# A change to a kernel

A Trainium2 kernel in Tile for eight cores. Each change is traced through the code before it is run; then its result is given, and at the end why.

## The reference

~~~python
import numpy as np
import jax
import jax.numpy as jnp
def _softmax(x, axis=-1):
    return jax.nn.softmax(x, axis=axis)
def _gelu(x):
    return jax.nn.gelu(x, approximate=True)
def _silu(x):
    return jax.nn.silu(x)
def _sigmoid(x):
    return jax.nn.sigmoid(x)
def _layernorm(x, axis=-1, eps=1e-05):
    m = jnp.mean(x, axis=axis, keepdims=True)
    v = jnp.var(x, axis=axis, keepdims=True)
    return (x - m) / jnp.sqrt(v + eps)
def _scatter_add(tgt, idx, src, axis=0):
    return tgt.at[idx].add(src)
def _segment_sum(src, seg, n):
    return jax.ops.segment_sum(src, seg, n)
kernel_name = 'mk_metaformer_d1_conv_nchw512_r2_04bee0'
def setup_float32(seed: int=0):
    np.random.seed(seed)
    _w = jnp.asarray
    def _rec_inputs():
        import jax
        import jax.numpy as jnp
        _gk = jax.random.key(0)
        x = 1.508e-05 + 1 * jax.random.normal(jax.random.fold_in(_gk, 1), (8, 256, 64, 64), jnp.float32)
        return x
    x = _rec_inputs()
    def _L0_conv_setup():
        import jax, jax.numpy as jnp
        import numpy as np
        CHANNELS = [256, 128, 64, 32]
        key = jax.random.key(0)
        x = jax.random.normal(key, (8, 256, 64, 64), dtype=jnp.float32)
        return {'x': x, 'ind': 0}
    _L0_conv_all = _L0_conv_setup()
    _L0_conv_in = {k: v for k, v in _L0_conv_all.items() if k in ()}
    del _L0_conv_all
    def _L0_ffn_setup():
        import jax, jax.numpy as jnp
        import numpy as np
        MARK_AX, OP_ADD, OP_SUB = (0, 1, 2)
        ALU_LO, ALU_HI = (16, 32)
        AX_CARRY_LO, AX_CARRY_HI = (48, 32)
        OPCODE_BASE = 40
        OUTPUT_LO, OUTPUT_HI, CARRY = (64, 72, 80)
        NIB_A, NIB_B, OP_START = (0, 1, 10)
        RESULT, CARRY_OUT = (50, 101)
        GE_POS, GE_DIM = (8, 80)
        OPC_ADD, OPC_SUB = (25, 26)
        B, S, D = (8, 2048, 256)
        def _decode_nibble(x, base):
            return jnp.argmax(x[..., base:base + 16] > 0.5, axis=-1).astype(x.dtype)
        def _pipeline(h, W, b):
            for i in range(3):
                h = jnp.einsum('bspd,od->bspo', h, W[i]) + b[i]
                if i < 2:
                    h = jax.nn.relu(h)
            return h
        key = jax.random.key(0)
        kx, k1, k2, k3, k4 = jax.random.split(key, 5)
        x_bd = jax.random.uniform(kx, (B, S, D), dtype=jnp.float32)
        Wa = jax.random.normal(k1, (3, GE_DIM, GE_DIM), dtype=jnp.float32) * 0.05
        ba = jax.random.normal(k2, (3, GE_DIM), dtype=jnp.float32) * 0.05
        Ws = jax.random.normal(k3, (3, GE_DIM, GE_DIM), dtype=jnp.float32) * 0.05
        bs = jax.random.normal(k4, (3, GE_DIM), dtype=jnp.float32) * 0.05
        return {'x_bd': x_bd, 'Wa': Wa, 'ba': ba, 'Ws': Ws, 'bs': bs}
    _L0_ffn_all = _L0_ffn_setup()
    _L0_ffn_in = {k: v for k, v in _L0_ffn_all.items() if k in ('Wa', 'ba', 'Ws', 'bs')}
    del _L0_ffn_all
    return {'x': x, 'L0_ffn_Wa': _L0_ffn_in['Wa'], 'L0_ffn_ba': _L0_ffn_in['ba'], 'L0_ffn_Ws': _L0_ffn_in['Ws'], 'L0_ffn_bs': _L0_ffn_in['bs']}
def reference_float32(x, L0_ffn_Wa, L0_ffn_ba, L0_ffn_Ws, L0_ffn_bs):
    import jax
    import jax.numpy as jnp
    def _L0_conv_ref(x, ind):
        import jax, jax.numpy as jnp
        import numpy as np
        CHANNELS = [256, 128, 64, 32]
        C = CHANNELS[ind]
        assert x.shape[1] == C
        kernel = jnp.full((C, 1, 3, 3), 1.0 / 9.0, dtype=x.dtype)
        out = jax.lax.conv_general_dilated(x, kernel, window_strides=(1, 1), padding=((1, 1), (1, 1)), feature_group_count=C, dimension_numbers=('NCHW', 'OIHW', 'NCHW'))
        return out
    def _L0_ffn_ref(x_bd, Wa, ba, Ws, bs):
        import jax, jax.numpy as jnp
        import numpy as np
        MARK_AX, OP_ADD, OP_SUB = (0, 1, 2)
        ALU_LO, ALU_HI = (16, 32)
        AX_CARRY_LO, AX_CARRY_HI = (48, 32)
        OPCODE_BASE = 40
        OUTPUT_LO, OUTPUT_HI, CARRY = (64, 72, 80)
        NIB_A, NIB_B, OP_START = (0, 1, 10)
        RESULT, CARRY_OUT = (50, 101)
        GE_POS, GE_DIM = (8, 80)
        OPC_ADD, OPC_SUB = (25, 26)
        B, S, D = (8, 2048, 256)
        def _decode_nibble(x, base):
            return jnp.argmax(x[..., base:base + 16] > 0.5, axis=-1).astype(x.dtype)
        def _pipeline(h, W, b):
            for i in range(3):
                h = jnp.einsum('bspd,od->bspo', h, W[i]) + b[i]
                if i < 2:
                    h = jax.nn.relu(h)
            return h
        x = x_bd
        Bsz, seq, _ = x.shape
        x_ge = jnp.zeros((Bsz, seq, GE_POS, GE_DIM), dtype=x.dtype)
        x_ge = x_ge.at[..., 0, NIB_A].set(_decode_nibble(x, ALU_LO))
        x_ge = x_ge.at[..., 1, NIB_A].set(_decode_nibble(x, ALU_HI))
        x_ge = x_ge.at[..., 0, NIB_B].set(_decode_nibble(x, AX_CARRY_LO))
        x_ge = x_ge.at[..., 1, NIB_B].set(_decode_nibble(x, AX_CARRY_HI))
        x_ge = x_ge.at[..., :, OP_START + OPC_ADD].set(x[..., OPCODE_BASE + OPC_ADD][..., None])
        x_ge = x_ge.at[..., :, OP_START + OPC_SUB].set(x[..., OPCODE_BASE + OPC_SUB][..., None])
        mark = x[..., MARK_AX] > 0.5
        m_add = mark & (x[..., OP_ADD] > 0.5)
        m_sub = mark & ~(x[..., OP_ADD] > 0.5) & (x[..., OP_SUB] > 0.5)
        active = (m_add | m_sub).astype(x.dtype)
        y_add = _pipeline(x_ge, Wa, ba)
        y_sub = _pipeline(x_ge, Ws, bs)
        y = jnp.where(m_add[..., None, None], y_add, jnp.where(m_sub[..., None, None], y_sub, x_ge))
        res_lo = jnp.clip(jnp.round(y[..., 0, RESULT]), 0, 15).astype(jnp.int32)
        res_hi = jnp.clip(jnp.round(y[..., 1, RESULT]), 0, 15).astype(jnp.int32)
        oh_lo = jax.nn.one_hot(res_lo, 16, dtype=x.dtype) * active[..., None]
        oh_hi = jax.nn.one_hot(res_hi, 16, dtype=x.dtype) * active[..., None]
        carry = (jnp.round(y[..., 1, CARRY_OUT]) > 0.5).astype(x.dtype) * active
        out = x
        out = out.at[..., OUTPUT_LO:OUTPUT_LO + 16].add(2.0 * oh_lo)
        out = out.at[..., OUTPUT_HI:OUTPUT_HI + 16].add(2.0 * oh_hi)
        out = out.at[..., CARRY].add(carry)
        return out
    def _gn(v, G=32, eps=1e-05):
        B_, C_, H_, W_ = v.shape
        g = v.reshape(B_, G, C_ // G, H_, W_)
        m = jnp.mean(g, axis=(2, 3, 4), keepdims=True)
        s = jnp.var(g, axis=(2, 3, 4), keepdims=True)
        return ((g - m) / jnp.sqrt(s + eps)).reshape(v.shape)
    def _ln_c(v, eps=1e-06):
        m = jnp.mean(v, axis=1, keepdims=True)
        s = jnp.var(v, axis=1, keepdims=True)
        return (v - m) / jnp.sqrt(s + eps)
    def _ln_t(v, eps=1e-05):
        m = jnp.mean(v, axis=-1, keepdims=True)
        s = jnp.var(v, axis=-1, keepdims=True)
        return (v - m) / jnp.sqrt(s + eps)
    def _to_tokens(v):
        B_, C_, H_, W_ = v.shape
        return v.reshape(B_, C_, H_ * W_).transpose(0, 2, 1)
    def _from_tokens(t, like):
        B_, C_, H_, W_ = like.shape
        return t.transpose(0, 2, 1).reshape(B_, C_, H_, W_)
    x = x + _L0_conv_ref(_ln_c(x), 0)
    t = _to_tokens(x)
    t = t + _L0_ffn_ref(_ln_t(t), L0_ffn_Wa, L0_ffn_ba, L0_ffn_Ws, L0_ffn_bs)
    x = _from_tokens(t, x)
    return x
_drawn_inputs = setup_float32
def setup_float32(seed=0):
    import zlib
    import numpy as np
    out = dict(_drawn_inputs(seed))
    spreads = {}
    factors = {}
    for name, (base, spread) in spreads.items():
        noise = np.random.default_rng([zlib.crc32(name.encode()), seed]).standard_normal(out[name].shape)
        drawn = base * np.exp(spread * noise) if base else spread * noise
        out[name] = jnp.asarray(drawn.astype(out[name].dtype))
    for name, factor in factors.items():
        out[name] = (out[name] * factor).astype(out[name].dtype)
    return out
def setup_inputs():
    return {k: jnp.asarray(v).astype(jnp.bfloat16) for k, v in setup_float32(0).items()}
def reference(**inputs):
    out = reference_float32(**{k: v.astype(jnp.float32) for k, v in inputs.items()})
    return jax.tree.map(lambda v: v.astype(jnp.bfloat16), out)
~~~

## The kernel

This version passes the check below.

~~~python
import numpy as np
import ml_dtypes
from concourse import mybir, bass
from concourse.libnrt import PhysicalAddress, get_dma_mask_from_physical, logical_to_physical_core_id
F32 = mybir.dt.float32
BF = mybir.dt.bfloat16
ACTF = mybir.ActivationFunctionType
OP = mybir.AluOpType
LOADS = [0, 2, 4, 8, 16, 32]
UNITS = [(0, 1), (1, 2)] + [(a, a + 2) for a in range(2, 32, 2)]
CHUNKS = [0, 2] + list(range(4, 33, 4))
DECODE = [(0, 8, "Pool"), (8, 16, "Pool"), (16, 24, "Pool"), (24, 32, "DVE")]
FFN_AFTER = {8: [("d", 0)], 16: [("d", 1), ("g", 0)], 18: [("g", 1), ("p", 0)], 22: [("g", 2)], 24: [("d", 2), ("g", 3), ("p", 1)],
             26: [("g", 4)], 30: [("d", 3), ("g", 5), ("p", 2), ("g", 6), ("g", 7), ("p", 3)]}
PIECES = [(0, 8), (8, 16), (16, 24), (24, 32)]
NB = 7
XN = 12
AHEAD = 0.05
EARLY = 0.5
LEAD = 21
LAT = {("PE", "PE"): 0.0, ("PE", "ACT"): 0.2, ("PE", "DVE"): 0.2, ("ACT", "ACT"): 0.03, ("Pool", "Pool"): 0.105, ("ACT", "Pool"): 0.1}
MAGIC = 12582912.0
def input_shard_spec():
    return {"x": (("core_a", "core_b", "hbm"), None, None, None)}
def _tables():
    p = np.arange(128)
    row, col = p // 64, p % 64
    near = np.abs(col[:, None] - col[None, :]) <= 1
    b_self = near
    b_prev = near & (row[:, None] == 1) & (row[None, :] == 0)
    b_next = near & (row[:, None] == 0) & (row[None, :] == 1)
    ident = np.eye(128)
    nib = np.broadcast_to((16 - np.arange(16))[None, :], (128, 16))
    idx = np.broadcast_to(np.arange(1, 17)[None, :], (128, 16))
    return np.concatenate([b_self, b_prev, b_next, ident, nib, idx], axis=1).astype(ml_dtypes.bfloat16)
def _rows():
    r = np.zeros((1, 789))
    for n in range(2):
        for pos in range(2):
            for k in range(4):
                r[0, (2 * n + pos) * 128 + 32 * k + 6 * n + 5] = 1.0
        r[0, 512 + 34 + 80 + 81 * n] = 1.0
    return r.astype(ml_dtypes.bfloat16)
class Planner:
    def __init__(self):
        self.ops = []
        self.banks = {}
    def add(self, eng, dur, deps, fn, prio, acq=None):
        engs = eng if isinstance(eng, tuple) else (eng,)
        durs = dur if isinstance(dur, tuple) else (dur,) * len(engs)
        self.ops.append(dict(e=dict(zip(engs, durs)), deps=[d for d in deps if d is not None], fn=fn, prio=prio, acq=acq))
        return len(self.ops) - 1
    def users(self, bank_op, ops):
        self.banks.setdefault(bank_op, set()).update(ops)
    def run(self):
        n = len(self.ops)
        end, where = [None] * n, [None] * n
        free = {}
        left = list(range(n))
        order = []
        slots = [0.0] * NB
        n_t = n_f = 0
        held = {}
        t_left = sum(o["acq"] == "T" for o in self.ops)
        of_bank = {}
        for b, us in self.banks.items():
            for u in us:
                of_bank.setdefault(u, []).append(b)
        waiting = {b: set(us) for b, us in self.banks.items()}
        def slot(kind, wanted):
            if not slots or (kind == "T" and wanted and n_t >= NB - 1) or (kind == "F" and t_left and n_f):
                return None
            return min(slots)
        wanted = False
        while left:
            cand = {}
            for i in left:
                o = self.ops[i]
                if any(end[d] is None for d in o["deps"]):
                    continue
                base = 0.0
                if o["acq"]:
                    wanted |= o["acq"] == "F"
                    base = slot(o["acq"], wanted)
                    if base is None:
                        continue
                for g, dur in o["e"].items():
                    r = base
                    for d in o["deps"]:
                        r = max(r, end[d] + LAT.get((where[d], g), 0.13))
                    cand.setdefault(g, []).append((max(r, free.get(g, 0.0)), o["prio"], i, dur))
            best = None
            for g, c in cand.items():
                t0 = min(c)[0]
                pick = min((q for q in c if q[0] <= t0 + (EARLY if q[1] < 25 else AHEAD)), key=lambda q: (q[1], q[0], q[2]))
                if best is None or pick[0] < best[0][0]:
                    best = (pick, g)
            (s, _, i, dur), g = best
            end[i], where[i] = s + dur, g
            if g != "DMA":
                free[g] = end[i]
            if self.ops[i]["acq"]:
                slots.remove(min(slots))
                held[i] = self.ops[i]["acq"]
                t_left -= held[i] == "T"
                n_t += held[i] == "T"
                n_f += held[i] == "F"
            for b in of_bank.get(i, ()):
                waiting[b].discard(i)
                if not waiting[b]:
                    slots.append(max(end[u] for u in self.banks[b]) + 0.15)
                    n_t -= held[b] == "T"
                    n_f -= held[b] == "F"
            order.append((s, len(order), i, g))
            left.remove(i)
        for s, _, i, g in sorted(order):
            if self.ops[i]["fn"]:
                self.ops[i]["fn"](g)
        return max(end)
def kernel(tc, ins, outs):
    nc = tc.nc
    x, out = ins["x"], outs[0]
    xv = x[:, :, :, :].rearrange("b (h p) r c -> p h (b r c)", h=2)
    ov = out[:, :, :, :].rearrange("b k r c -> k b (r c)")
    weights = (ins["L0_ffn_Wa"], ins["L0_ffn_Ws"])
    biases = (ins["L0_ffn_ba"], ins["L0_ffn_bs"])
    tab_dram = nc.inline_tensor(_tables(), name="tables")
    row_dram = nc.inline_tensor(_rows(), name="rows")
    NCK = len(CHUNKS) - 1
    with tc.sbuf_pool(name="big", bufs=1) as big, tc.sbuf_pool(name="ring", bufs=3) as ring, \
            tc.psum_pool(name="ps", bufs=1) as ps:
        land = big.tile([128, 8, 8192], BF, name="land")
        landF = big.tile([128, 8, 1024], BF, name="landF")
        xs = big.tile([128, 2, 4096], BF, name="xs")
        xn = big.tile([128, 12, 256], BF, name="xn")
        tab = big.tile([128, 544], BF, name="tab")
        jc = big.tile([128, 2, 256], BF, name="jc")
        mcol = big.tile([128, 1], BF, name="mcol")
        bits = big.tile([128, 32, 64], BF, name="bits")
        s32 = big.tile([128, 32, 32], BF, name="s32")
        base = big.tile([128, 32, 6], BF, name="base")
        feat = big.tile([128, 8, 4, 32], BF, name="feat")
        m_sb = big.tile([128, 32], F32, name="m_sb")
        ssq = big.tile([128, 2, 32], F32, name="ssq")
        junk = [big.tile([128, 256], BF, name=f"junk{i}") for i in range(4)]
        pw = big.tile([80, 2, 2, 81], BF, name="pw")
        w2n = big.tile([81, 277], BF, name="w2n")
        bcol = big.tile([80, 2, 3], BF, name="bcol")
        apad = big.tile([81, 2, 2, 128], BF, name="apad")
        w1t = big.tile([128, 324], BF, name="w1t")
        wz = big.tile([128, 128], BF, name="wz")
        w1 = big.tile([128, 4, 324], BF, name="w1")
        w2 = big.tile([128, 4, 81], BF, name="w2")
        w3 = big.tile([81, 6], BF, name="w3")
        mk = big.tile([128, 2, 32], BF, name="mk")
        act = big.tile([128, 32], F32, name="act")
        ft = big.tile([128, 8, 128], BF, name="ft")
        h2s = [big.tile([81, 2, 512], BF, name=f"h2{i}") for i in range(3)]
        h1 = [big.tile([128, 3, 512], BF, name=f"h1{i}") for i in range(3)]
        bself, bprev, bnext = tab[:, 0:128], tab[:, 128:256], tab[:, 256:384]
        ident, nibw, idx16 = tab[:, 384:512], tab[:, 512:528], tab[:, 528:544]
        own = land[:, 0, :]
        banks, pair = {}, {}
        misc = ps.tile([128, 512], F32, name="misc")
        mps = misc[:, 0:32]
        yps = misc[:, 64:256].rearrange("p (t n k) -> p t n k", n=2, k=3)
        nc.vector.memset(wz[:], 0.0)
        nc.vector.memset(jc[:], -1.0 / 256)
        warm = wz[:].unsqueeze(1).to_broadcast([128, 4, 128])
        nc.vector.memset(mcol[:], 1.0 / 256)
        nc.vector.memset(apad[:], 0.0)
        nc.vector.memset(w2n[:], 0.0)
        nc.vector.memset(base[:, :, 5:6], 1.0)
        hot = ring.tile([128, 1], F32, name="hot")
        nc.scalar.activation(out=hot[:], in_=wz[:, 0:1], func=ACTF.Sqrt)
        def load(i):
            a, b = LOADS[i] * 128, LOADS[i + 1] * 128
            nc.sync.dma_start(out=xs[:, :, a:b], in_=xv[:, :, a:b])
        load(0)
        load(1)
        nc.sync.dma_start(out=tab[:], in_=tab_dram[:, :])
        for i in range(2, len(LOADS) - 2):
            load(i)
        for n in range(2):
            wv = weights[n][:, :, :].rearrange("l o d -> o l d")
            nc.sync.dma_start(out=pw[:, n, :, 0:80], in_=wv[:, 0:3:2, :])
            nc.sync.dma_start(out=w2n[0:80, 34 + 81 * n:114 + 81 * n], in_=wv[:, 1, :])
            nc.sync.dma_start(out=bcol[:, n, :], in_=biases[n][:, :].rearrange("l o -> o l"), allow_slow_non_contiguous=True)
        load(len(LOADS) - 2)
        nc.sync.dma_start(out=apad[80:81].rearrange("p n q c -> p (n q c)"), in_=row_dram[:, 0:512])
        nc.sync.dma_start(out=w2n[80:81, :], in_=row_dram[:, 512:789])
        for h, off in ((0, -160), (0, 96), (1, -32)):
            nc.gpsimd.affine_select(out=jc[:, h, :], in_=jc[:, h, :], pattern=[[1, 256]], compare_op=OP.not_equal,
                                    fill=255.0 / 256, base=off, channel_multiplier=-1)
        P = Planner()
        t_load, t = [], 2.6
        for i in range(len(LOADS) - 1):
            t += 0.2 * (LOADS[i + 1] - LOADS[i]) + (0.42 if i == 2 else 0.0)
            if i == len(LOADS) - 2:
                t_weights = P.add("DMA", t - 2.0, [], None, 0)
            t_load.append(P.add("DMA", t, [], None, 0))
        uses = [0]
        def take():
            uses[0] += 1
            return uses[0], []
        def bank(b):
            if b not in banks:
                banks[b] = ps.tile([128, 512], F32, name="T", bufs=NB)
            return banks[b][:]
        def px(t, n=1):
            v = bank(pair[t]).rearrange("p (a c) -> p a c", a=2)
            return v[:, t % 2 if t > 1 else 0, :] if n == 1 else v
        def bc(ap, n, m):
            return ap.unsqueeze(2).to_broadcast([128, n, m])
        def spans(a, b):
            m = (a // (XN) + 1) * XN
            return [(a, b)] if b <= m else [(a, m), (m, b)]
        def sl(a, b):
            return slice(a % (XN), a % (XN) + b - a)
        def warmup(_):
            for i in range(6):
                nc.tensor.matmul(misc[:], lhsT=wz[:], rhs=warm, start=True, stop=True, skip_group_check=True)
        P.add("PE", 2.5, [], warmup, -1)
        sends = []
        tin, xns, mcps, fins, convs, touts, evacs = {}, {}, {}, {}, [], [], []
        def stage_tin(a, b):
            k = take()[0]
            for t in range(a, b):
                pair[t] = k
            ld = t_load[[i for i in range(len(LOADS) - 1) if LOADS[i] <= b - 1][-1]]
            def f(_):
                for j in range(b - a):
                    c = (a + j) * 128
                    for h in range(2):
                        nc.tensor.matmul(px(a + j), lhsT=xs[:, h, c:c + 128], rhs=jc[:, h, :],
                                         start=(j == 0 and h == 0), stop=True, skip_group_check=True)
            c = P.add("PE", 0.25 * (b - a), [ld], f, 10 * a - LEAD, acq="T")
            for t in range(a, b):
                tin[t] = c
        nsq = [0]
        def square(k, t, deps, prio):
            def f(_):
                nsq[0] += 1
                nc.scalar.activation(out=junk[nsq[0] % 4][:], in_=px(t), func=ACTF.Square, accum_out=ssq[:, k, t:t + 1])
            return P.add("ACT", 0.36, deps, f, prio)
        small = {}
        def stage_a(a, b):
            n, pr = b - a, 10 * a - LEAD
            sq = [square(0, t, [tin[t]], pr) for t in range(a, b)]
            st = {}
            def fsq(_):
                st["s"] = ring.tile([128, 2, 4], F32, name="sa", bufs=6)
                nc.scalar.activation(out=st["s"][:, 0, 0:n], in_=ssq[:, 0, a:b], func=ACTF.Sqrt, scale=81.0 / 256, bias=81e-6)
            c = P.add("ACT", 0.1, sq, fsq, pr)
            c = P.add("DVE", 0.08, [c], lambda _: nc.vector.reciprocal(st["s"][:, 1, 0:n], st["s"][:, 0, 0:n]), pr)
            lo = a
            while lo < b:
                hi = min(b, lo // 2 * 2 + 2)
                prev = [convs[i] for i, (p, q) in enumerate(UNITS[:len(convs)]) if p - 1 < hi - XN and lo - XN < q + 1]
                def fx(_, lo=lo, hi=hi):
                    if hi - lo == 2:
                        nc.vector.tensor_tensor(xn[:, sl(lo, hi), :], px(lo, 2), bc(st["s"][:, 1, lo - a:hi - a], 2, 256), OP.mult)
                    else:
                        nc.vector.tensor_tensor(xn[:, lo % (XN), :], px(lo), st["s"][:, 1, lo - a:hi - a].to_broadcast([128, 256]), OP.mult)
                d = P.add("DVE", 0.07 + 0.267 * (hi - lo), [c] + prev, fx, pr)
                for t in range(lo, hi):
                    xns[t] = d
                lo = hi
        mlast = []
        def means(a, b, prio):
            ld = t_load[[i for i in range(len(LOADS) - 1) if LOADS[i] < b][-1]]
            def mm(_):
                for t in range(a, b):
                    for h in range(2):
                        nc.tensor.matmul(mps[:, t:t + 1], lhsT=xs[:, h, t * 128:t * 128 + 128], rhs=mcol[:],
                                         start=(h == 0), stop=(h == 1), skip_group_check=True)
            c = P.add("PE", 0.055 * (b - a), [ld] + mlast, mm, prio)
            mlast[:] = [P.add("DVE", 0.07, [c], lambda _: nc.vector.tensor_copy(m_sb[:, a:b], mps[:, a:b]), prio)]
            for t in range(a, b):
                mcps[t] = mlast[0]
        def slots(t0, t1):
            a, b = [q for q in PIECES if q[0] <= t0 < q[1]][0]
            v = s32[:, a:b, :].rearrange("p (i k) f -> p k i f", k=4)
            m = (b - a) // 4
            if (t0, t1) == (a, b):
                return v
            k, i = divmod(t0 - a, m)
            if t1 - t0 <= m:
                return v[:, k, i:i + t1 - t0, :]
            return v[:, k:k + (t1 - t0) // m, :, :]
        def S(t):
            return xs[:, :, t * 128:(t + 1) * 128]
        def stage_b(a, b):
            n, pr = b - a, 10 * a
            def conv(_):
                def mm(lo, hi, w, off):
                    for q0, q1 in spans(lo + off, hi + off):
                        o0 = q0 - off
                        o = px(o0, 2) if q1 - q0 == 2 else px(o0)
                        r = xn[:, sl(q0, q1), :] if q1 - q0 == 2 else xn[:, q0 % (XN), :]
                        nc.tensor.matmul(o, lhsT=w, rhs=r, start=False, stop=True, skip_group_check=True)
                mm(a, b, bself, 0)
                if max(a, 1) < b:
                    mm(max(a, 1), b, bprev, -1)
                mm(a, min(b, 31), bnext, 1)
            cvs = [P.add("PE", 0.35 * n, [xns[t] for t in range(max(a - 1, 0), min(b + 1, 32))], conv, pr)]
            convs.append(cvs[-1])
            sq = [square(1, t, cvs, pr) for t in range(a, b)]
            st = {}
            def fsq(_):
                st["s"] = ring.tile([128, 4, 2], F32, name="sb", bufs=6)
                nc.scalar.activation(out=st["s"][:, 0, 0:n], in_=ssq[:, 1, a:b], func=ACTF.Sqrt, scale=0.25 / 256, bias=0.25e-5)
            thr = P.add("ACT", 0.1, sq, fsq, pr)
            rc = P.add("DVE", 0.08, [thr], lambda _: nc.vector.reciprocal(st["s"][:, 1, 0:n], st["s"][:, 0, 0:n]), pr)
            g = P.add("DVE", 0.07, [rc], lambda _: nc.vector.tensor_scalar(st["s"][:, 2, 0:n], st["s"][:, 1, 0:n], 0.5, 1.0, OP.mult, OP.add), pr)
            def pv(lo, hi):
                return px(a, 2)[:, :, lo:hi] if n == 2 else px(a)[:, lo:hi].unsqueeze(1)
            cmp = OP.is_le if [q for q in DECODE if q[0] <= a < q[1]][0][2] == "Pool" else OP.is_gt
            bt = P.add("DVE", 0.07 + 0.067 * n, [thr], lambda _: nc.vector.tensor_tensor(
                bits[:, a:b, :], pv(160, 224), bc(st["s"][:, 0, 0:n], n, 64), cmp), pr + 2)
            uu = P.add("DVE", 0.075, [rc], lambda _: nc.vector.tensor_tensor(
                base[:, a:b, 3:5], pv(225, 227), bc(st["s"][:, 1, 0:n], n, 2), OP.mult), pr + 2)
            def fs(g_):
                for j in range(n):
                    gg, mm, t = st["s"][:, 2, j:j + 1], m_sb[:, a + j:a + j + 1], px(a + j).rearrange("p (h c) -> p h c", h=2)
                    if g_ == "ACT":
                        nc.scalar.activation(out=S(a + j), in_=t, func=ACTF.Identity, scale=gg, bias=mm)
                    else:
                        nc.vector.scalar_tensor_tensor(S(a + j), t, gg, mm.unsqueeze(2).to_broadcast([128, 2, 128]), OP.mult, OP.add)
            ss = [P.add(("DVE", "ACT") if a >= 4 else "DVE", (0.40 * n, 0.45 * n) if a >= 4 else 0.4 * n,
                        [g, mcps[a], mcps[b - 1], bt, uu], fs, pr)]
            fins[(a, b)] = [bt, uu] + ss
            view = lambda: bank(pair[a]).bitcast(BF)[:, 0:512].rearrange("p (h c) -> p h c", h=2)
            def tout(_):
                O = view()
                for j in range(n):
                    for h in range(2):
                        nc.tensor.transpose(O[:, h, j * 128:(j + 1) * 128], S(a + j)[:, h, :], ident)
            to = P.add("PE", 0.11 * n, ss, tout, pr)
            touts.append(to)
            c0, c1 = [c for c in zip(CHUNKS, CHUNKS[1:]) if c[0] <= a < c[1]][0]
            o0 = (a - c0) * 128
            evacs.append(P.add(("DVE", "ACT"), (0.07 + 0.134 * n, 0.05 + 0.213 * n), [to], lambda g: copy(
                g, own[:, c0 * 256:c1 * 256].rearrange("p (h c) -> p h c", h=2)[:, :, o0:o0 + n * 128], view()[:, :, 0:n * 128]), pr))
            P.users(tin[a], evacs[-1:])
            if b == c1:
                kc = CHUNKS.index(c0)
                P.add("Pool", 0.3, evacs[-1:], lambda _: sends[0](kc), -1)
        def weight_prep(prio):
            res = []
            wk = misc[:, 64:388]
            cols = lambda n, pos, f: apad[0:80, n, pos, 6 * n + f::32]
            wide = lambda v: v.to_broadcast([80, 4])
            w = []
            clear = P.add("Pool", 1.1, [], lambda _: nc.gpsimd.memset(w1[:], 0.0), 30)
            def pool(dur, f, d=(t_weights,)):
                w.append(P.add("Pool", dur, list(d), lambda _: f(), prio))
                return w[-1]
            for n in range(2):
                p0 = pw[:, n, 0, :]
                pool(0.13, lambda n=n, p0=p0: nc.gpsimd.tensor_copy(cols(n, 0, 0), wide(p0[:, 0:1])))
                pool(0.13, lambda n=n, p0=p0: nc.gpsimd.tensor_copy(cols(n, 0, 2), wide(p0[:, 1:2])))
                pool(0.15, lambda n=n, p0=p0: nc.gpsimd.tensor_tensor(cols(n, 1, 1), wide(p0[:, 0:1]), wide(p0[:, 1:2]), OP.add))
                for pos in range(2):
                    pool(0.18, lambda n=n, p0=p0, pos=pos: nc.gpsimd.tensor_scalar(
                        apad[0:80, n, pos, :].rearrange("p (k c) -> p k c", k=4)[:, :, 6 * n + 3:6 * n + 5],
                        p0[:, 35:37].unsqueeze(1).to_broadcast([80, 4, 2]), 0.5, None, OP.mult))
                pool(0.13, lambda n=n: nc.gpsimd.tensor_copy(apad[0:80, n, :, 6 * n + 5::32], bcol[:, n, 0:1].unsqueeze(1).to_broadcast([80, 2, 4])))
            pool(0.13, lambda: nc.gpsimd.tensor_copy(w2n[0:80, 114:196:81], bcol[:, :, 1]))
            pool(0.13, lambda: nc.gpsimd.tensor_copy(pw[:, :, 1, 80], bcol[:, :, 2]))
            def step(mm, dur, ev, evd):
                c = P.add("PE", dur, w + mlast, lambda _: mm(), prio)
                c = P.add(("DVE", "ACT"), evd, [c], ev, prio)
                mlast[:] = [c]
                res.append(c)
            def mm1():
                for pos in range(2):
                    for n in range(2):
                        c = (2 * pos + n) * 81
                        nc.tensor.matmul(wk[:, c:c + 81], lhsT=apad[:, n, pos, :], rhs=ident[0:81, 0:81], start=True, stop=True, skip_group_check=True)
            step(mm1, 0.2, lambda g: copy(g, w1t[:], wk), (0.41, 0.32))
            for k in range(4):
                res.append(pool(0.42, lambda k=k: nc.gpsimd.tensor_copy(w1[32 * k:32 * k + 32, k, :], w1t[32 * k:32 * k + 32, :]), (mlast[0], clear)))
            def tr():
                for i, (lo, hi) in enumerate(((34, 162), (162, 277), (0, 115), (115, 196))):
                    nc.tensor.matmul(wk[0:hi - lo, 81 * i:81 * i + 81], lhsT=w2n[:, lo:hi], rhs=ident[0:81, 0:81],
                                     start=True, stop=True, skip_group_check=True)
            def ev(g):
                for lo, hi, rows in ((0, 1, 128), (1, 3, 115), (3, 4, 81)):
                    copy(g, w2[0:rows, lo:hi, :], wk[0:rows, 81 * lo:81 * hi].rearrange("p (i c) -> p i c", c=81))
            step(tr, 0.2, ev, (0.55, 0.5))
            def tr3():
                for n in range(2):
                    nc.tensor.matmul(wk[0:81, 80 * n:80 * n + 80], lhsT=pw[:, n, 1, :], rhs=ident[0:80, 0:80],
                                     start=True, stop=True, skip_group_check=True)
            def ev3(g):
                v = wk[0:81, 0:160].rearrange("p (n c) -> p n c", n=2)
                copy(g, w3[:, 0:2], v[:, :, 50])
                copy(g, w3[:, 2:6].rearrange("p (n c) -> p n c", n=2), v[:, :, 50:80:29])
            step(tr3, 0.1, ev3, (0.15, 0.15))
            return res
        def copy(g, o, i):
            if g == "ACT":
                nc.scalar.activation(out=o, in_=i, func=ACTF.Copy)
            else:
                nc.vector.tensor_copy(o, i)
        def decode(a, b, eng, deps, prio):
            return (decode_pool if eng == "Pool" else decode_dve)(a, b, deps, prio)
        def to_feat(a, b, fs, prio):
            bb = take()[0]
            i0, i1 = a // 4, b // 4
            pt = lambda: bank(bb).bitcast(BF)[:, 0:128 * (i1 - i0)].rearrange("p (i c) -> p i c", c=128)
            def tr(_):
                for i in range(i0, i1):
                    nc.tensor.transpose(pt()[:, i - i0, :], feat[:, i, :, :].rearrange("p k f -> p (k f)"), ident)
            c0_ = c = P.add("PE", 0.06 * (i1 - i0), fs, tr, prio, acq="F")
            c = P.add(("ACT", "DVE"), (0.05 + (i1 - i0) * 0.107, 0.07 + (i1 - i0) * 0.134), [c], lambda g: copy(g, ft[:, i0:i1, :], pt()), prio)
            P.users(c0_, [c])
            return c
        def decode_pool(a, b, deps, prio):
            n = b - a
            cell = {}
            def op(cols, f, d):
                return P.add("Pool", 0.14 + 0.0022 * n * cols, d, lambda _: f(), prio)
            tt = nc.gpsimd.tensor_tensor
            V, Z = (lambda lo, hi, st=1: cell["v"][:, 0:n, lo:hi:st]), (lambda lo, hi, st=1: cell["z"][:, 0:n, lo:hi:st])
            def f0():
                cell["v"] = ring.tile([128, 8, 45], BF, name="pv", bufs=1)
                cell["z"] = ring.tile([128, 8, 45], BF, name="pz", bufs=1)
                cell["t"] = ring.tile([128, 8, 12], BF, name="pt", bufs=1)
                tt(Z(0, 24), bits[:, a:b, 16:64:2], bits[:, a:b, 17:64:2], OP.mult)
            z = op(24, f0, deps + prev_decode[:1])
            v = op(24, lambda: tt(V(0, 24), bits[:, a:b, 16:64:2], Z(0, 24), OP.add), [z])
            lo, m = 0, 24
            while m > 3:
                hi, h = lo + m, m // 2
                t = op(h, lambda lo=lo, hi=hi, h=h: tt(cell["t"][:, 0:n, 0:h], Z(lo, hi, 2), V(lo + 1, hi, 2), OP.mult), [z, v])
                z = op(h, lambda lo=lo, hi=hi, h=h: tt(Z(hi, hi + h), Z(lo, hi, 2), Z(lo + 1, hi, 2), OP.mult), [z])
                v = op(h, lambda lo=lo, hi=hi, h=h: tt(V(hi, hi + h), V(lo, hi, 2), cell["t"][:, 0:n, 0:h], OP.add), [t])
                lo, m = hi, h
            z = op(3, lambda: nc.gpsimd.tensor_scalar(cell["t"][:, 0:n, 0:3], Z(42, 45), -1.0, 1.0, OP.mult, OP.add), [z])
            def fp():
                cell["p"] = ring.tile([128, 8, 4], BF, name="pp", bufs=1)
                nc.gpsimd.tensor_scalar(cell["p"][:, 0:n, 0:3], bits[:, a:b, 0:3], -1.0, 1.0, OP.mult, OP.add)
            p = op(3, fp, deps)
            e0 = op(1, lambda: tt(mk[:, 0, a:b], cell["p"][:, 0:n, 0], cell["p"][:, 0:n, 1], OP.mult), [p])
            e1 = op(1, lambda: tt(cell["p"][:, 0:n, 3], cell["p"][:, 0:n, 0], cell["p"][:, 0:n, 2], OP.mult), [p])
            c = op(3, lambda: tt(base[:, a:b, 0:3], V(42, 45), cell["t"][:, 0:n, 0:3], OP.mult), [z, v])
            e1 = op(1, lambda: tt(mk[:, 1, a:b], cell["p"][:, 0:n, 3], bits[:, a:b, 1], OP.mult), [e1])
            op(1, lambda: tt(act[:, a:b], mk[:, 0, a:b], mk[:, 1, a:b], OP.add), [e0, e1])
            ff = feat[:].rearrange("p i k f -> p (i k) f")
            fs = [op(6, lambda m=m: tt(ff[:, a:b, 6 * m:6 * m + 6], base[:, a:b, :], mk[:, m, a:b].unsqueeze(2).to_broadcast([128, n, 6]), OP.mult),
                     [c, e0, e1]) for m in range(2)]
            return to_feat(a, b, fs, prio)
        def decode_dve(a, b, deps, prio):
            n = b - a
            cell = {}
            def chain(dur, f, d):
                return P.add("DVE", dur, d, lambda _: f(), prio)
            def f0():
                cell["q"] = ring.tile([128, 8, 3, 16], BF, name="qt", bufs=1)
                nc.vector.tensor_tensor(cell["q"][:, 0:n], bits[:, a:b, 16:64].rearrange("p t (k i) -> p t k i", k=3),
                                        nibw.unsqueeze(1).unsqueeze(1).to_broadcast([128, n, 3, 16]), OP.mult)
            c = chain(0.07 + n * 48 / 1920, f0, deps + prev_decode)
            for w in (8, 4, 2, 1):
                def fm(w=w):
                    q = cell["q"][:, 0:n]
                    nc.vector.tensor_tensor(q[:, :, :, 0:w], q[:, :, :, 0:w], q[:, :, :, w:2 * w], OP.max)
                c = chain(0.07 + n * 3 * w / 1920, fm, [c])
            def fz():
                cell["z"] = ring.tile([128, 8, 3], BF, name="z", bufs=1)
                nc.vector.tensor_scalar(cell["z"][:, 0:n], cell["q"][:, 0:n, :, 0], 0.0, 16.0, OP.is_gt, OP.mult)
            c = chain(0.08, fz, [c])
            c = chain(0.1, lambda: nc.vector.tensor_tensor(base[:, a:b, 0:3], cell["z"][:, 0:n], cell["q"][:, 0:n, :, 0], OP.subtract), [c])
            e0 = chain(0.08, lambda: nc.vector.tensor_tensor(mk[:, 0, a:b], bits[:, a:b, 0], bits[:, a:b, 1], OP.mult), deps)
            def f2():
                cell["m"] = ring.tile([128, 8], BF, name="ms0", bufs=1)
                nc.vector.tensor_tensor(cell["m"][:, 0:n], bits[:, a:b, 0], bits[:, a:b, 2], OP.mult)
            e1 = chain(0.08, f2, deps + prev_decode)
            e1 = chain(0.08, lambda: nc.vector.scalar_tensor_tensor(mk[:, 1, a:b], bits[:, a:b, 1], 0.5, cell["m"][:, 0:n], OP.is_lt, OP.mult), [e1])
            chain(0.08, lambda: nc.vector.tensor_tensor(act[:, a:b], mk[:, 0, a:b], mk[:, 1, a:b], OP.add), [e0, e1])
            ff = feat[:].rearrange("p i k f -> p (i k) f")
            fs = []
            for m in range(2):
                fs.append(chain(0.17, lambda m=m: nc.vector.tensor_tensor(
                    ff[:, a:b, 6 * m:6 * m + 6], base[:, a:b, :], mk[:, m, a:b].unsqueeze(2).to_broadcast([128, n, 6]), OP.mult), [c, e0, e1]))
            return to_feat(a, b, fs, prio)
        def relu(g, o, i):
            if g == "ACT":
                nc.scalar.activation(out=o, in_=i, func=ACTF.Relu)
            else:
                nc.vector.tensor_scalar(o, i, 0.0, None, OP.max)
        yops, l2s, done = {}, {}, {}
        EV, EVT = ("ACT", "DVE"), (0.48, 0.6)
        def group(i, deps, prio):
            hb = h1[i % 3]
            h2 = h2s[i % 3]
            h1s, l3 = [], []
            for j, (lo, hi) in enumerate(((0, 128), (128, 243), (243, 324))):
                b, d = take()
                def l1(_, b=b, lo=lo, hi=hi):
                    for k in range(4):
                        nc.tensor.matmul(bank(b)[0:hi - lo, k * 128:(k + 1) * 128], lhsT=w1[:, k, lo:hi], rhs=ft[:, i, :],
                                         start=True, stop=True, skip_group_check=True)
                c0_ = c = P.add("PE", 0.24, deps, l1, prio, acq="F")
                c = P.add(EV, EVT, [c] + l2s.get(i - 3, []), lambda g, b=b, j=j, r=hi - lo: relu(g, hb[0:r, j, :], bank(b)[0:r, :]), prio)
                P.users(c0_, [c])
                h1s.append(c)
            for pos in range(2):
                b, d = take()
                rows = ((0, 0, 128), (1, 1, 115)) if pos == 0 else ((2, 1, 115), (3, 2, 81))
                def l2(_, b=b, rows=rows):
                    for q, (wi, hi, r) in enumerate(rows):
                        nc.tensor.matmul(bank(b)[0:81, :], lhsT=w2[0:r, wi, :], rhs=hb[0:r, hi, :], start=(q == 0), stop=(q == 1), skip_group_check=True)
                c0_ = c = P.add("PE", 0.45, [h1s[hi] for _, hi, _ in rows], l2, prio, acq="F")
                l2s.setdefault(i, []).append(c)
                c = P.add(EV, EVT, [c] + yops.get(i - 3, []), lambda g, b=b, pos=pos: relu(g, h2[:, pos, :], bank(b)[0:81, :]), prio)
                P.users(c0_, [c])
                def l3f(_, pos=pos):
                    for k in range(4):
                        o = yps[:, 4 * i + k, :, 0] if pos == 0 else yps[:, 4 * i + k, :, 1:3]
                        nc.tensor.matmul(o, lhsT=h2[:, pos, k * 128:(k + 1) * 128], rhs=w3[:, 0:2] if pos == 0 else w3[:, 2:6],
                                         start=True, stop=True, skip_group_check=True)
                l3.append(P.add("PE", 0.15, [c], l3f, prio))
            yops[i] = l3
        def post(pi, prio):
            a, b = PIECES[pi]
            n = b - a
            deps = [d for i in range(a // 4, b // 4) for d in yops[i]]
            st = {}
            def ch(dur, f, d):
                return P.add("DVE", dur, d, lambda _: f(), prio)
            def f0():
                st["y0"] = ring.tile([128, 8, 3], F32, name="y0", bufs=2)
                st["y1"] = ring.tile([128, 8, 3], F32, name="y1", bufs=2)
                st["e"] = ring.tile([128, 8, 2], BF, name="e", bufs=2)
                st["c"] = ring.tile([128, 8], BF, name="c", bufs=2)
                st["eq"] = ring.tile([128, 2, 8, 16], BF, name="eq", bufs=2)
                nc.vector.tensor_tensor(st["y0"][:, 0:n], yps[:, a:b, 0, :], mk[:, 0, a:b].unsqueeze(2).to_broadcast([128, n, 3]), OP.mult)
            c0 = ch(0.12, f0, deps + done.get(pi - 2, []))
            gat = [d for u, f in fins.items() if a <= u[0] < b for d in f]
            def fgat():
                nc.gpsimd.tensor_copy(slots(a, b), xs[:, 1, a * 128:b * 128].rearrange("p (k i c) -> p k i c", k=4, c=128)[:, :, :, 96:128])
            gt = P.add("Pool", 0.1 + n * 32 / 1000, gat, lambda _: fgat(), prio)
            c1 = ch(0.12, lambda: nc.vector.tensor_tensor(st["y1"][:, 0:n], yps[:, a:b, 1, :], mk[:, 1, a:b].unsqueeze(2).to_broadcast([128, n, 3]), OP.mult), [c0])
            c = ch(0.12, lambda: nc.vector.tensor_tensor(st["y0"][:, 0:n], st["y0"][:, 0:n], st["y1"][:, 0:n], OP.add), [c0, c1])
            cc_ = ch(0.1, lambda: nc.vector.scalar_tensor_tensor(st["c"][:, 0:n], st["y0"][:, 0:n, 2], 0.5, act[:, a:b], OP.is_gt, OP.mult), [c])
            cc_ = ch(0.1, lambda: nc.vector.tensor_tensor(slots(a, b)[:, :, :, 16], slots(a, b)[:, :, :, 16], st["c"][:, 0:n].rearrange("p (k i) -> p k i", k=4), OP.add), [cc_, gt])
            y = lambda: st["y1"][:, 0:n, 0:2]
            c = ch(0.1, lambda: nc.vector.tensor_scalar(y(), st["y0"][:, 0:n, 0:2], 0.0, 15.0, OP.max, OP.min), [c])
            c = ch(0.1, lambda: nc.vector.tensor_scalar(y(), y(), MAGIC, MAGIC - 1.0, OP.add, OP.subtract), [c])
            c = ch(0.1, lambda: nc.vector.tensor_tensor(st["e"][:, 0:n], y(), act[:, a:b].unsqueeze(2).to_broadcast([128, n, 2]), OP.mult), [c])
            last = [cc_]
            q = ch(0.07 + n * 32 / 960, lambda: nc.vector.tensor_tensor(
                st["eq"][:, :, 0:n], st["e"][:, 0:n, :].rearrange("p t w -> p w t").unsqueeze(3).to_broadcast([128, 2, n, 16]),
                idx16.unsqueeze(1).unsqueeze(1).to_broadcast([128, 2, n, 16]), OP.is_equal), [c])
            q = ch(0.07 + n * 32 / 3840, lambda: nc.vector.tensor_scalar(st["eq"][:, :, 0:n], st["eq"][:, :, 0:n], 2.0, None, OP.mult), [q])
            for w in range(2):
                def fs(w=w):
                    d = slots(a, b)[:, :, :, 8 * w:8 * w + 16]
                    nc.vector.tensor_tensor(d, d, st["eq"][:, w, 0:n].rearrange("p (k i) f -> p k i f", k=4), OP.add)
                last = [ch(0.07 + n * 16 / 960, fs, [q] + last)]
            done[pi] = last
            m = n // 4
            bb, d = take()
            pt = lambda: bank(bb).bitcast(BF)[:, 0:128 * m].rearrange("p (i c) -> p i c", c=128)
            def tr(_):
                for i in range(m):
                    nc.tensor.transpose(pt()[:, i, :], s32[:, a + 4 * i:a + 4 * i + 4, :].rearrange("p k f -> p (k f)"), ident)
            c0_ = c = P.add("PE", 0.06 * m, last, tr, prio, acq="F")
            o = landF[:, 0, a * 32:b * 32].rearrange("p (i c) -> p i c", i=m)
            c = P.add(("ACT", "DVE"), (0.05 + 0.107 * m, 0.07 + 0.134 * m), [c], lambda g: copy(g, o, pt()), prio)
            P.users(c0_, [c])
            P.add("Pool", 0.3, [c], lambda _: sends[0](NCK + pi), -1)
        prev_decode = [P.add("Pool", 0.9, [], lambda _: nc.gpsimd.memset(feat[:], 0.0), 30)]
        nexta = 0
        wp, fd = [], {}
        def ffn(what, prio):
            kind, i = what
            if kind == "d":
                a, b, eng = DECODE[i]
                deps = [d for u, f in fins.items() if a <= u[0] < b for d in f]
                c = decode(a, b, eng, deps, prio)
                prev_decode[:] = [c]
                for j in range(a // 4, b // 4):
                    fd[j] = c
            elif kind == "g":
                group(i, [fd[i]] + wp, prio)
            else:
                post(i, prio)
        for a, b in ((0, 4), (4, 8), (8, 16), (16, 32)):
            means(a, b, 5 * a + 12)
        wp = weight_prep(175)
        for a, b in UNITS:
            while nexta < len(UNITS) and (nexta == 0 or UNITS[nexta - 1][1] < min(b + 1, 32)):
                p, q = UNITS[nexta]
                stage_tin(p, q)
                stage_a(p, q)
                nexta += 1
            stage_b(a, b)
            for k, what in enumerate(FFN_AFTER.get(a, ())):
                ffn(what, (10 * a + 25 if what[0] == "d" else (900 if what[0] == "p" else 1000) + 10 * a + 20 + 10 * k))
        def store(lo, hi, a, b):
            src = land[:, lo:hi, a * 256:b * 256].rearrange("p b (h c) -> p h b c", h=2)
            for ch0, p0, p1, h in ((96, 0, 128, 0), (224, 0, 32, 1), (0, 32, 96, 1)):
                nc.sync.dma_start(out=ov[ch0:ch0 + p1 - p0, lo:hi, a * 128:b * 128], in_=src[p0:p1, h])
        def store_f(lo, hi, a, b):
            w = (b - a) * 32
            for k in range(4):
                px = a * 128 + k * w
                nc.sync.dma_start(out=ov[64:96, lo:hi, px:px + w], in_=landF[32 * k:32 * k + 32, lo:hi, a * 32:b * 32])
        NP = len(PIECES)
        def send(k):
            for arm in tc.SwitchCoreId([mybir.EngineType.Pool], n=256):
                r = arm.logical % 8
                if r == 0:
                    if k == 0:
                        cc.wait_entry_barrier(synchronizes=[land[:, 1:8, :], landF[:, 1:8, :]])
                    continue
                dst = PhysicalAddress.from_phys(logical_to_physical_core_id(arm.logical - r, arm.node_id_4, trn_type="TRN2"), node_id=arm.node_id_4)
                t, a, b = (land, CHUNKS[k] * 256, CHUNKS[k + 1] * 256) if k < NCK else (landF, PIECES[k - NCK][0] * 32, PIECES[k - NCK][1] * 32)
                cc.remote_dma(t[:, r, a:b], t[:, 0, a:b], remote_sem=cc.sems[k], pid=dst.pnc, routing_id=dst.rid,
                              dma_engine_mask=get_dma_mask_from_physical(arm.pa.phys, dst.phys))
        sends.append(send)
        with tc.collective(replica_groups=[list(range(8))], shared_outs=[land[:, 1:8, :], landF[:, 1:8, :]], sems=NCK + NP) as cc:
            with tc.manual_schedule(engines={mybir.EngineType.PE, mybir.EngineType.Activation, mybir.EngineType.DVE, mybir.EngineType.Pool}):
                P.run()
            for arm in tc.SwitchCoreId([mybir.EngineType.Pool, mybir.EngineType.SP], n=256):
                r = arm.logical % 8
                base_id = arm.logical - r
                dst = PhysicalAddress.from_phys(logical_to_physical_core_id(base_id, arm.node_id_4, trn_type="TRN2"), node_id=arm.node_id_4)
                if r == 0:
                    n = sum(get_dma_mask_from_physical(logical_to_physical_core_id(base_id + s, arm.node_id_4, trn_type="TRN2"), dst.phys).bit_count()
                            for s in range(1, 8))
                    for k in range(NCK):
                        cc.wait_inc(cc.sems[k], n, acquire=[land[:, 1:8, CHUNKS[k] * 256:CHUNKS[k + 1] * 256]])
                    for k, (a, b) in enumerate(PIECES):
                        cc.wait_inc(cc.sems[NCK + k], n, acquire=[landF[:, 1:8, a * 32:b * 32]])
                    store(0, 1, CHUNKS[0], CHUNKS[1])
                    store(1, 8, CHUNKS[0], CHUNKS[1])
                    for k in range(1, NCK):
                        store(0, 8, CHUNKS[k], CHUNKS[k + 1])
                    for a, b in PIECES:
                        store_f(0, 8, a, b)
~~~

## The check

Each version is built for the chip and then run in the instruction-level simulator with its race detector on. The run must end, and the outputs must be finite and agree with the reference within bounds. A version can fail by a data race, a semaphore race, a deadlock, NaN or inf, wrong values, a read of memory that it has not written, or a refusal by the build. The simulator fills memory that was never written with NaN and refuses most reads of bytes that still belong to an earlier tile. Tile gives a tile its slot at its first write; tiles of one tag take their slots in the order in which the code first writes them, while other ready work may be reordered; a deadlock over slots is found when the kernel is built.

## Change 1, to the kernel above

~~~diff
--- before.py
+++ after.py
@@ -33,6 +33,14 @@
     nib = np.broadcast_to((16 - np.arange(16))[None, :], (128, 16))
     idx = np.broadcast_to(np.arange(1, 17)[None, :], (128, 16))
     return np.concatenate([b_self, b_prev, b_next, ident, nib, idx], axis=1).astype(ml_dtypes.bfloat16)
+def _center():
+    c = np.arange(256)
+    j = np.full((128, 2, 256), -1.0 / 256)
+    for h in range(2):
+        ch = (c + 160) % 256 - 128 * h
+        ok = (ch >= 0) & (ch < 128)
+        j[ch[ok], h, c[ok]] = 255.0 / 256
+    return j.reshape(128, 512).astype(ml_dtypes.bfloat16)
 def _rows():
     r = np.zeros((1, 789))
     for n in range(2):
@@ -125,6 +133,7 @@
     weights = (ins["L0_ffn_Wa"], ins["L0_ffn_Ws"])
     biases = (ins["L0_ffn_ba"], ins["L0_ffn_bs"])
     tab_dram = nc.inline_tensor(_tables(), name="tables")
+    jc_dram = nc.inline_tensor(_center(), name="center")
     row_dram = nc.inline_tensor(_rows(), name="rows")
     NCK = len(CHUNKS) - 1
     with tc.sbuf_pool(name="big", bufs=1) as big, tc.sbuf_pool(name="ring", bufs=3) as ring, \
@@ -165,7 +174,6 @@
         mps = misc[:, 0:32]
         yps = misc[:, 64:256].rearrange("p (t n k) -> p t n k", n=2, k=3)
         nc.vector.memset(wz[:], 0.0)
-        nc.vector.memset(jc[:], -1.0 / 256)
         warm = wz[:].unsqueeze(1).to_broadcast([128, 4, 128])
         nc.vector.memset(mcol[:], 1.0 / 256)
         nc.vector.memset(apad[:], 0.0)
@@ -176,6 +184,7 @@
         def load(i):
             a, b = LOADS[i] * 128, LOADS[i + 1] * 128
             nc.sync.dma_start(out=xs[:, :, a:b], in_=xv[:, :, a:b])
+        nc.sync.dma_start(out=jc[:], in_=jc_dram[:, :].rearrange("p (h c) -> p h c", h=2))
         load(0)
         load(1)
         nc.sync.dma_start(out=tab[:], in_=tab_dram[:, :])
@@ -189,11 +198,8 @@
         load(len(LOADS) - 2)
         nc.sync.dma_start(out=apad[80:81].rearrange("p n q c -> p (n q c)"), in_=row_dram[:, 0:512])
         nc.sync.dma_start(out=w2n[80:81, :], in_=row_dram[:, 512:789])
-        for h, off in ((0, -160), (0, 96), (1, -32)):
-            nc.gpsimd.affine_select(out=jc[:, h, :], in_=jc[:, h, :], pattern=[[1, 256]], compare_op=OP.not_equal,
-                                    fill=255.0 / 256, base=off, channel_multiplier=-1)
         P = Planner()
-        t_load, t = [], 2.6
+        t_load, t = [], 2.65
         for i in range(len(LOADS) - 1):
             t += 0.2 * (LOADS[i + 1] - LOADS[i]) + (0.42 if i == 2 else 0.0)
             if i == len(LOADS) - 2:
~~~

### Trace

1. The hunks in order.
 - New `_center()`: a host table of shape (128, 512) in bf16, viewed as [128, 2, 256].
 - `jc_dram`: a new inline DRAM tensor named "center".
 - The VectorE `memset(jc[:], -1.0 / 256)` is removed.
 - A sync-queue DMA into `jc` is added ahead of `load(0)`.
 - The three GpSimd `affine_select` calls on `jc` are removed.
 - The planner's start time goes from 2.6 to 2.65, touching only planned order and the choice of engine.

2. Is the new DMA legal? `jc` is `big.tile([128, 2, 256], BF)`, 1024 bytes per partition. The source `[128, 512]` bf16 is rearranged "p (h c) -> p h c" with h=2, giving [128, 2, 256]. Dtypes match, so there is no cast, which the Trainium skill's page on DMA would tie to GpSimd. The partition is dim 0 on the SBUF side, and each row is a contiguous run. Names `center`, `tables` and `rows` are distinct. Legal.

3. Who writes `jc` before its first read? The only reader is `stage_tin`: `rhs=jc[:, h, :]`. It is issued inside `P.run()`, after the DMA in program order. The DMA covers all 128 partitions and all 512 columns, so nothing stays unwritten. Tile tracks the write of the tile and makes the PE wait on it; `tab` reaches the PE transposes through the same kind of write and read. `t_load` entries only steer the planner's estimate and are not synchronisation. No unwritten read and no race here.

4. What goes with the removed block? The memset and the affine_selects were the only VectorE and GpSimd writers of `jc`. Their waits included memset before select and select before matmul. Both producers are gone and the DMA replaces them. The neighbours on the queues are unaffected: `memset(mcol[:], ...)` on VectorE, and on Pool the planned `memset(feat[:], 0.0)` and `memset(w1[:], 0.0)`.

5. Does the 0.05 shift endanger slots? `run()` recomputes start times, removes a slot on each "T" or "F" acquire, and emits in sorted start order. A bank is returned only after all its users are planned. The limits, `n_t >= NB - 1` and `t_left and n_f`, do not depend on the number 2.65. Engine choices for pairs such as ("DVE", "ACT") may move, but each `fn` receives the chosen engine and handles both. No cycle is visible in the printed lines.

6. Are the numbers in the table representable? 255/256 = 0.99609375 is eight one-bits, exact in bf16; -1/256 is a power of two. Same constants as before.

7. Are the positions the same as before? The removed calls keep the input where `base + c - p != 0` and fill 255/256 where it is zero.
 - h=0, base -160: c = p + 160, p = 0..95 filling c = 160..255. Input channel 0 goes to column 160.
 - h=0, base 96: c = p - 96, p = 96..127 filling c = 0..31. Channel 96 goes to column 0.
 - h=1, base -32: c = p + 32, p = 0..127 filling c = 32..159. Channel 128 goes to column 32.
 
 With ch = p + 128h this is one map: c = (ch + 160) mod 256, hence ch = (c + 96) mod 256.

8. The new code has `ch = (c + 160) % 256 - 128 * h`, the shift of 160 applied to the column instead of to the channel. By hand:
 - c=0: (160) - 128 = 32 for h=1, so channel 160. Before: channel 96.
 - c=32: 192, channel 192. Before: channel 128.
 - c=160: 320 mod 256 = 64, h=0, channel 64. Before: channel 0.
 - c=255: 415 mod 256 = 159, channel 159. Before: 351 mod 256 = 95.
 
 Every column takes a channel 64 higher than before. The inverse shift of 160 is 96, and 160 is not its own inverse modulo 256 (320 is not 0), so the two never agree. Each column still gets exactly one entry 255/256, so the matrix is a valid centering, only permuted differently.

9. Do the consumers follow the old or the new layout? None was edited.
 - Decode: `pv(160, 224)` feeds `bits`, whose columns 0..2 are used as the mark, add and sub channels and 16..63 as nibbles. That needs column 160 to be channel 0; now it is channel 64.
 - `pv(225, 227)` must be channels 65 and 66 (OPCODE_BASE + 25, + 26): 225 + 96 = 321 mod 256 = 65 under the old map. Now it is (225 + 160) mod 256 = 129.
 - `fgat` takes `xs[:, 1, ...]` columns 96..127 within h=1, column 224..255, which the output places at channels 64..95: 224 + 96 = 320 mod 256 = 64 under the old map; now 128.
 - `store`: h=0 partitions 0..127 go to `ov[96:224]`, h=1 partitions 0..31 to `ov[224:256]`, 32..95 to `ov[0:64]`. Column 0 is stored as channel 96, yet now holds channel 160.

10. Could the residual undo the shift? `fs` writes `S(a + j)` from `px` scaled by `gg` plus `m_sb`, the per-pixel mean over channels. There is no other copy of x in channel order: `px` comes only from `stage_tin` and the convolution, which mixes pixels and not columns. So nearly all output channels carry the data of a channel 64 higher. The inputs are independent normal draws, so the difference is of order one.

11. Does anything turn NaN or fail earlier? Column sums of squares are unchanged by a permutation, so the variances and `reciprocal` stay positive and finite. The decode works on other finite values. Nothing hangs on data.

12. Weighing: the access, ordering and slot checks close; the permutation error is certain on every schedule and reaches the whole output. The forecast is a finite result with channels shifted by 64, failing the comparison.

Verdict before the run: it gives wrong values (chance of passing: 3 in 100).

### Result

The version gave wrong values.

~~~text
AssertionError: relative error 1.416011e+00 > 2e-2
assert 1.4160112949225987 < 0.02
~~~

## Trying a fix

Steps 8 and 9 of the trace already found this fault: `ch = (c + 160) % 256 - 128 * h` puts each channel in the wrong column. The relative error 1.416011e+00 against 2e-2 is near the square root of 2, what unrelated values of equal spread give. The repair must supply the map of step 7, with 96.

~~~diff
--- before.py
+++ after.py
@@ -38,5 +38,5 @@
     j = np.full((128, 2, 256), -1.0 / 256)
     for h in range(2):
-        ch = (c + 160) % 256 - 128 * h
+        ch = (c + 96) % 256 - 128 * h
         ok = (ch >= 0) & (ch < 128)
         j[ch[ok], h, c[ok]] = 255.0 / 256
~~~

With 96, column 160 holds channel 0, column 0 channel 96 and column 32 channel 128, the entries that the three `affine_select` calls filled, so `jc` is element for element the old one. The patch changes only table values; shapes, queues and planned times stay. What remains is a second fault hidden by the wrong values, such as an order shifted by 2.65, but the failing run already reached the comparison with that schedule. Chance of passing: 96 in 100.

The patched version passed the check.

The run confirms the map with 96 in the simulator, with the table, its DMA and 2.65 kept; the patched version was not run on a chip. The patch cures the fault, adds no order and gives up nothing. The forecast's "shifted by 2.65" is false: 2.65 is the new start, 0.05 the shift. `_center` could instead run over channels and write column (ch + 160) % 256. No run tested 2.65 alone.

## Why change 1 failed

The rule comes from the code: the matrix that places channels in columns and every reader of those columns must use one map. Before the change the three `affine_select` calls fixed that map through their base offsets, and the readers were written to it. The table is constant data, so by the code a chip would compute the same wrong output (not run).

The trace in hindsight. The forecast before the run of change 1 was right, and by the right cause. Steps 7 and 8 decided it, and step 9 confirmed that no consumer was edited.

Two slips are in step 10. It says "nearly all output channels carry the data of a channel 64 higher"; all 256 do, since a shift of 64 modulo 256 leaves no column in place, as step 8 itself says. It also says "There is no other copy of x in channel order", but `xs` holds x in that order until `fs` overwrites it through `S(a + j)`. The conclusion holds, because `fs` does not read those bytes.

The failing run reached the comparison with a finite error, and the patched version passed. So the doubts closed in steps 2, 3, 5 and 11 (legality, unwritten `jc`, slots, NaN) are settled for the simulator.

To carry over. When an on-chip table built by index conditions is replaced by a host table, solve both for the same variable and compare a few entries, because a map from channel to column and its inverse can use different shifts (160 and 96 here).
